# A change to a kernel

A Trainium2 kernel in raw Bass. Each change is traced through the code before it is run; then its result is given, and at the end why.

## The inputs

From the reference program:

~~~python
kernel_name = 'mk_gnn_preln_d4_gnn_r64_5a35c5'
~~~

The reference program's inputs, by name, type and shape:

~~~text
x: float32 [10000, 512]
src: int32 [5000]
dst: int32 [5000]
edge_attr_128: float32 [5000, 128]
edge_type_8: int32 [5000]
edge_weight: float32 [5000]
L0_gnn_W1: float32 [640, 1280]
L0_gnn_b1: float32 [1280]
L0_gnn_W2: float32 [1280, 1280]
L0_gnn_b2: float32 [1280]
L0_gnn_W3: float32 [1792, 640]
L0_gnn_b3: float32 [640]
L0_gnn_W4: float32 [640, 512]
L0_gnn_b4: float32 [512]
L1_gnn_W: float32 [512, 512]
L1_gnn_a_src: float32 [8, 64]
L1_gnn_a_dst: float32 [8, 64]
L1_gnn_et_emb: float32 [8, 8]
L1_gnn_ln_gamma: float32 [512]
L1_gnn_ln_beta: float32 [512]
L2_gnn_W: float32 [512, 512]
L2_gnn_b: float32 [512]
L3_gnn_W_gcn: float32 [512, 128]
L3_gnn_b_gcn: float32 [128]
L3_gnn_W_fc: float32 [512, 128]
L3_gnn_b_fc: float32 [512]
~~~

## The kernel

This version passes the check below. Parts that the changes do not touch are left out, as marked.

~~~python
import concourse.bass as bass
from concourse import mybir
from contextlib import ExitStack
F32 = mybir.dt.float32
F32R = mybir.dt.float32r
I32 = mybir.dt.int32
U32 = mybir.dt.uint32
U16 = mybir.dt.uint16
ALU = mybir.AluOpType
ACT = mybir.ActivationFunctionType
P = 128
NODES = 10000
# ... lines 13 to 15 left out
IN = F + FE
HID = 2 * IN
KF = F // P
KI = IN // P
KH = HID // P
HEADS = 8
HD = F // HEADS
GW = F // 2
HALF = IN // 2
GROUP = 4
NEW = P - 1
ET = 40
# ... lines 28 to 32 left out
ROWS_E = ET * P
# ... lines 34 to 46 left out
def over(ap, shape):
    return ap.broadcast_to(shape)
def layer_norm_stats(dve, rows, st, steps, base, var_ready):
    for i, row in enumerate(rows):
        dve.bn_stats(st["raw"][:, i, :], row).then_inc(steps, 1)
    dve.wait_ge(steps, base + len(rows))
    dve.sem_inc(st["go"], 1)
    for i in range(len(rows)):
        dve.bn_aggr(st["mv"][:, i, :], st["raw"][:, i, :]).then_inc(var_ready, 1)
def layer_norm_std(act, st, eps):
    return act.activation(st["std"][:, :], st["mv"][:, :, 1], ACT.Sqrt, bias=eps[:, 0:1])
# ... lines 58 to 77 left out
    def sem(self, name):
        self.sems.append(self.nc.alloc_semaphore(name))
        return self.sems[-1]
# ... lines 81 to 90 left out
def split_on_act(act, raw, hi, loaded, count, hi_done):
    act.wait_ge(loaded, count)
    act.copy(hi, raw).then_inc(hi_done, 1)
def split_on_dve(dve, raw, hi, lo, hi_done, count, lo_done):
    dve.wait_ge(hi_done, count)
    dve.tensor_tensor(lo, raw, hi.bitcast(F32), ALU.subtract).then_inc(lo_done, 1)
def three(pe, out, a, b, first, last):
    (ah, al), (bh, bl) = a, b
    pe.matmul(out, ah, bh, start=first, stop=False)
    pe.matmul(out, ah, bl, start=False, stop=False)
# ... lines 101 to 108 stand in the diff
    onehot_ready, hist_read, hist_done = sem("a_onehot"), sem("a_hist_read"), sem("a_hist")
    count_ready, root_ready = sem("a_count"), sem("a_root")
# ... lines 111 to 119 stand in the diff
        wgt = sb("wgt", [P, ET])
        emb = sb("emb", [P, HEADS * HEADS])
        hl = sb("hl", [P, 4, ET], I32)
        within = sb("within", [P, ET], I32)
        last = sb("last", [P, ET])
        val = sb("val", [P, ET])
        iota_i = sb("iotai", [P, P], I32)
        iota_f = sb("iotaf", [P, P])
        slot_i = sb("sloti", [P, ET], I32)
        first_i = sb("firsti", [P, ET], I32)
        goes, head_ends, head_i, ends = sb("goes", [P, ET]), sb("headends", [P, ET]), sb("headi", [ET, 1], I32), sb("ends", [ET, 1])
# ... lines 131 to 134 left out
        onehot = sb("onehot", [P, 4, GROUP, P])
        zeros = sb("zeros", [P, 2 * NT])
        ones = sb("ones", [P, 2])
        stt = core.stats(st, "ax")
# ... lines 139 to 145 stand in the diff
        b2c = sb("b2c", [P, KH])
        b2h, b2l = sb("b2h", [P, KH, P], F32R), sb("b2l", [P, KH, P], F32R)
        hist = core.ps(st, "a_hist_ps", [P, 2, 512])
        fold = core.ps(st, "a_fold_ps", [P, 4, 512])
        c2p = core.ps(st, "a_c2_ps", [P, 2, 512])
        by_block = lambda ap: ap.rearrange("p (k n) -> p k n", n=IN)
        X8 = l0["X"][:, :, :, :].rearrange("p b j f -> p (b j) f")
        W3raw = by_block(raw[:, :])
        W3h = by_block(l0["W1h"][:, :, :].rearrange("p k n -> p (k n)"))
        W3l = by_block(l0["W1l"][:, :, :].rearrange("p k n -> p (k n)"))
        W1raw = raw[:, :].rearrange("p (k n) -> p k n", n=HID)
        def blocks(engine, body):
            with engine.Fori(0, KH // 2 - 1) as it:
                for b in range(2):
                    body(it, b, True)
            body(KH // 2 - 1, 0, True)
            body(KH // 2 - 1, 1, False)
        assert 2 * (KH // 2 - 1) == 2 * GROUP
        with nc.Block() as block:
            @block.sync
            def _(sp):
# ... lines 167 to 176 stand in the diff
                                 ).then_inc(w2_loaded[k % 2], 16)
                    if k == 3:
                        sp.wait_ge(w3_lo, 5)
# ... lines 180 to 212 stand in the diff
                        split(*((it, 1) if b == 0 else (it + 1, 0)))
                    act.wait_ge(fold_ready, it * 2 + (b + 1))
                    for h in range(2):
                        act.copy(l0["W23h"][:, it * 2 + b, h * HALF:(h + 1) * HALF],
                                 fold[:, 2 * b + h, 0:HALF]).then_inc(fold_hi, 1)
                with act.Fori(0, KH // 2 - 1) as it:
                    for b in range(2):
                        body(it, b, True)
                act.wait_ge(var_ready, 2 * GROUP)
                layer_norm_std(act, stt, keep["eps"]).then_inc(std_ready, 1)
                body(KH // 2 - 1, 0, True)
                act.wait_ge(norm_ready, 1)
# ... lines 225 to 236 stand in the diff
                pool.iota(slot_i[:, :], [[P, ET]], base=1, channel_multiplier=1).then_inc(iota_ready, 1)
                pool.iota(first_i[:, :], [[1, ET]], base=ROWS_E + 1, channel_multiplier=0).then_inc(iota_ready, 1)
                pool.memset(zeros[:, :], 0.0).then_inc(zero_ready, 1)
                pool.memset(ones[:, :], 1.0).then_inc(ones_ready, 1)
# ... lines 241 to 244 left out
                pool.memset(keep["rows"][:, ROWS_E:], 0).then_inc(zero_ready, 1)
                pool.wait_ge(idx_loaded, 16 * 7)
                pool.sem_inc(go, 1)
                for i, x in enumerate(tiles(l0["X"])):
                    pool.indirect_dma_start(x, None, a["x"][:, :], bass.IndirectOffsetOnAxis(keep["src"][:, i:i + 1], 0),
                                            bounds_check=NODES - 1, oob_is_err=False).then_inc(x_loaded, 16)
            @block.vector
            def _(dve):
                n = 0
                def step(ins):
                    nonlocal n
                    n += 1
# ... lines 257 to 265 stand in the diff
                for k, ids in enumerate((src_i, dst_i)):
                    step(dve.tensor_scalar(hl[:, 2 * k, :], ids[:, :], 2, 127, ALU.logical_shift_right, ALU.bitwise_and))
                    step(dve.tensor_scalar(within[:, :], ids[:, :], GROUP - 1, None, ALU.bitwise_and))
                    step(dve.tensor_scalar(hl[:, 2 * k + 1, :], ids[:, :], 9, 2, ALU.logical_shift_right, ALU.logical_shift_left))
                    step(dve.tensor_tensor(hl[:, 2 * k + 1, :], hl[:, 2 * k + 1, :], within[:, :], ALU.add))
                step(dve.tensor_tensor(last[:, :], dst_i[:, :], nxt_i[:, :], ALU.not_equal))
                step(dve.tensor_tensor(val[:, :], last[:, :], slot_i[:, :], ALU.mult))
                step(dve.tensor_tensor(at_head[:, :], dst_i[:, :], keep["heads"][:, :], ALU.is_equal))
                step(dve.tensor_tensor(move[:, :], first_i[:, :], slot_i[:, :], ALU.subtract))
                step(dve.tensor_tensor(move[:, :], move[:, :], at_head[:, :], ALU.mult))
                step(dve.tensor_tensor(move[:, :], move[:, :], slot_i[:, :], ALU.add))
                step(dve.tensor_tensor(val2[:, :], last[:, :], move[:, :], ALU.mult))
                dve.tensor_tensor(head_ends[:, :], last[:, :], at_head[:, :], ALU.mult).then_inc(ends_ready, 1)
                dve.wait_ge(ends_ready, 1)
# ... lines 280 to 300 stand in the diff
                        split(*((it, 1) if b == 0 else (it + 1, 0)))
                    if stat:
                        dve.bn_stats(stt["raw"][:, bass.ds(g, 1), :].rearrange("p o c -> p (o c)"),
                                     X8[:, bass.ds(g, 1), :].rearrange("p o f -> p (o f)")).then_inc(ln_step, 1)
                    dve.wait_ge(hist_read, g)
                    for q, (part, width) in enumerate(((0, P), (1, NT), (2, P), (3, NT))):
                        cols = over(hl[:, part, bass.ds(g * GROUP, GROUP)].unsqueeze(2), [P, GROUP, width])
                        dve.tensor_tensor(onehot[:, q, :, 0:width], over(iota_f[:, 0:width].unsqueeze(1), [P, GROUP, width]),
                                          cols, ALU.is_equal).then_inc(onehot_ready, 1)
                    dve.wait_ge(onehot_ready, g * 6 + 4)
                    for k, v in enumerate((val, val2)):
                        dve.tensor_tensor(rowed[:, :, k * NT:(k + 1) * NT], onehot[:, 3, :, 0:NT],
                                          over(v[:, bass.ds(g * GROUP, GROUP)].unsqueeze(2), [P, GROUP, NT]),
                                          ALU.mult).then_inc(onehot_ready, 1)
                    for h in range(2):
                        dve.wait_ge(fold_hi, it * 4 + (2 * b + h + 1))
                        dve.tensor_tensor(l0["W23l"][:, it * 2 + b, h * HALF:(h + 1) * HALF], fold[:, 2 * b + h, 0:HALF],
                                          l0["W23h"][:, it * 2 + b, h * HALF:(h + 1) * HALF].bitcast(F32),
                                          ALU.subtract).then_inc(fold_lo, 1)
                fac = keep["fac"][:, :, :]
                def factors(types):
                    if 0 in types:
                        step(dve.memset(fac, 1.0))
                    for k in types:
                        step(dve.tensor_scalar(pick[:, :], typ_i[:, :], float(k), None, ALU.is_equal))
                        step(dve.tensor_tensor(term[:, :, :], over(pick[:, :].unsqueeze(2), [P, ET, HEADS]),
                                               over(emb[:, k * HEADS:(k + 1) * HEADS].unsqueeze(1), [P, ET, HEADS]), ALU.mult))
                        step(dve.tensor_tensor(fac, fac, term[:, :, :], ALU.add))
# ... lines 329 to 335 stand in the diff
                dve.wait_ge(ln_step, 2 * GROUP)
                for i in range(2 * GROUP):
                    dve.bn_aggr(stt["mv"][:, i, :], stt["raw"][:, i, :]).then_inc(var_ready, 1)
# ... lines 339 to 341 left out
                body(KH // 2 - 1, 0, True)
                factors(range(HEADS // 2, HEADS))
                body(KH // 2 - 1, 1, False)
                step(dve.tensor_copy(keep["wgt"][:, :], wgt[:, :]))
# ... lines 346 to 351 stand in the diff
                step(dve.tensor_scalar(far[:, :], keep["has"][:, 0:NT], -FAR, FAR - 1.0, ALU.mult, ALU.add))
                step(dve.memset(keep["slot"][:, :], 1 << 20))
                step(dve.memset(keep["slot2"][:, :], 1 << 20))
                step(dve.memset(keep["dis"][:, NT:NT + 8], 0.0))
                step(dve.memset(keep["has"][:, NT:NT + 8], 0.0))
                step(dve.tensor_tensor(keep["dis2"][:, :], keep["dis"][:, :], keep["dis"][:, :], ALU.mult))
# ... lines 358 to 373 stand in the diff
                    g = it * 2 + b
                    pe.wait_ge(w2_lo, g + 1)
                    pe.wait_ge(fold_lo, it * 4 + (2 * b + 2))
                    for h in range(2):
                        w = slice(h * HALF, (h + 1) * HALF)
                        for k in range(KH):
                            if h == 0 and k % 2 == 0:
                                pe.wait_ge(w3_lo, k // 2 + 1)
                            mm = three(pe, fold[:, 2 * b + h, 0:HALF], (W2h[:, b, k, :], W2l[:, b, k, :]),
                                       (W3h[:, k, w], W3l[:, k, w]), k == 0, k == KH - 1)
                    mm.then_inc(fold_ready, 1)
                    pe.wait_ge(onehot_ready, g * 6 + 6)
                    for j in range(GROUP):
                        pe.matmul(hist[:, 0, 0:NT], onehot[:, 0, j, :], onehot[:, 1, j, 0:NT], start=False, stop=False)
                        mm = pe.matmul(hist[:, 1, 0:2 * NT], onehot[:, 2, j, :], rowed[:, j, :], start=False, stop=False)
                    mm.then_inc(hist_read, 1)
                pe.sem_inc(fold_lo, 4)
# ... lines 391 to 393 left out
                pe.wait_ge(b2_lo, 1)
                for k in range(KH):
                    if k % 2 == 0:
                        pe.wait_ge(w3_lo, k // 2 + 1)
                    for h in range(2):
                        w = slice(h * HALF, (h + 1) * HALF)
# ... lines 400 to 409 stand in the diff
def turn_plan(r, t):
    during = ((0, 1), (2, 3), (4,), ())[t % GROUP]
    return (r, 1, during) if t < GROUP else (r + 1, 0, during)
def layer0_edges(nc, core, a, keep, l0, T0):
    sem = core.sem
# ... lines 415 to 427 left out
    with ExitStack() as st:
        sb = lambda n, s, d=F32: core.sb(st, "b_" + n, s, d)
        X = l0["X"]
        attr = sb("attr", [P, 2, GROUP, FE])
        idx = sb("idx", [P, 2 * GROUP], I32)
        stt = core.stats(st, "b")
        hTh, hTl = sb("hTh", [P, KI, GROUP * P], F32R), sb("hTl", [P, KI, GROUP * P], F32R)
        R = sb("R", [P, GROUP * P])
        Rh, Rl = sb("Rh", [P, KH, GROUP * P], F32R), sb("Rl", [P, KH, GROUP * P], F32R)
# ... lines 437 to 446 left out
        rows16 = keep["rows"]
        SW = (HALF, HALF + 2)
        with nc.Block() as block:
            @block.gpsimd
            def _(pool):
                with pool.Fori(0, ER) as r:
                    pool.tensor_copy(idx[:, :], keep["src"][:, bass.ds(r * (2 * GROUP) + 2 * GROUP, 2 * GROUP)]).then_inc(idx_staged, 1)
                    pool.wait_ge(idx_staged, r + 1)
                    pool.wait_ge(tp_ready, r * (2 * KI) + 2 * KI)
                    pool.sem_inc(go, 1)
                    for i in range(2 * GROUP):
                        pool.indirect_dma_start(X[:, i // GROUP, i % GROUP, :], None, a["x"][:, :],
                                                bass.IndirectOffsetOnAxis(idx[:, i:i + 1], 0),
# ... lines 460 to 464 left out
            def _(sp):
                for b in range(2):
                    sp.dma_start(attr[:, b, :, :], a["attr_win"][:, b, :, :]).then_inc(attr_loaded[b], 16)
                with sp.Fori(0, ER) as r:
                    for t in range(2 * GROUP):
                        if t == 3:
                            sp.wait_ge(tp_ready, r * (2 * KI) + 2 * KI)
# ... lines 472 to 479 left out
            def _(act):
                def root(r):
# ... lines 482 to 488 left out
                def transposed(r, b, chunks):
                    for c in chunks:
# ... lines 491 to 493 left out
                        act.copy(hTh[:, c, :], tp[:, (5 * b + c) % 2, :]).then_inc(hT_hi, 1)
                def hidden(r, b, m):
# ... lines 496 to 500 left out
                    act.activation(R[:, :], hid[:, m % 2, :], ACT.Relu, bias=l0["b1"][:, m:m + 1]).then_inc(relu_ready, 1)
                    act.activation(Rh[:, m, :], hid[:, m % 2, :], ACT.Relu, bias=l0["b1"][:, m:m + 1]).then_inc(hid_hi, 1)
                def carry_out(r, t):
                    act.wait_ge(sum_ready, r * 8 + (t + 1))
                    act.wait_ge(row_ready, r * 8 + (t + 1))
                    act.copy(carry[0:1, 0:HALF], s[0:1, 0, 0:HALF]).then_inc(carry_ready, 1)
                    act.copy(carry[0:1, HALF:IN + 2], s[0:1, 1, 0:HALF + 2]).then_inc(carry_ready, 1)
                def edge_rows(r, t):
                    nr, nb, during = turn_plan(r, t)
                    for h in range(2):
                        act.wait_ge(y_ready[h], r * 8 + (t + 1))
                        act.copy(Yh[:, t % 2, h * HALF:(h + 1) * HALF], y[:, h, 0:HALF]).then_inc(y_hi, 1)
# ... lines 513 to 519 left out
                    act.copy(Yh[0:1, t % 2, :], carry[0:1, :]).then_inc(row_hi, 1)
# ... lines 521 to 540 left out
            def _(dve):
                dve.memset(ones[:, :], 1.0).then_inc(dve_init, 1)
                dve.wait_ge(dve_init, 1)
                dve.tensor_copy(Yh[:, :, IN:IN + 2], over(ones[:, :].unsqueeze(1), [P, 2, 2])).then_inc(dve_init, 1)
                dve.tensor_scalar(Yl[:, :, IN:IN + 2], over(ones[:, :].unsqueeze(1), [P, 2, 2]), 0.0, None, ALU.mult).then_inc(dve_init, 1)
# ... lines 546 to 552 left out
                def transposed(r, b, chunks):
                    for c in chunks:
                        dve.wait_ge(hT_hi, r * 10 + (5 * b + c + 1))
                        dve.tensor_tensor(hTl[:, c, :], tp[:, (5 * b + c) % 2, :], hTh[:, c, :].bitcast(F32),
                                          ALU.subtract).then_inc(tp_free, 1)
                def hidden(r, b, m):
                    dve.wait_ge(hid_hi, r * 20 + (10 * b + m + 1))
                    dve.tensor_tensor(Rl[:, m, :], R[:, :], Rh[:, m, :].bitcast(F32), ALU.subtract).then_inc(hid_lo, 1)
# ... lines 561 to 566 left out
                def sums(r, t):
                    dve.wait_ge(carry_ready, r * 16 + (2 * t + 2))
                    dve.reciprocal(inv[:, :], s[:, 1, HALF:HALF + 1]).then_inc(cnt_inv, 1)
# ... lines 570 to 575 left out
                def edge_rows(r, t):
                    nr, nb, during = turn_plan(r, t)
                    for h in range(2):
                        w = slice(h * HALF, (h + 1) * HALF)
                        dve.wait_ge(y_hi, r * 16 + (2 * t + h + 1))
                        dve.tensor_tensor(Yl[:, t % 2, w], y[:, h, 0:HALF], Yh[:, t % 2, w].bitcast(F32),
                                          ALU.subtract).then_inc(y_out[h], 1)
# ... lines 583 to 585 left out
                    dve.tensor_tensor(Yl[0:1, t % 2, :], carry[0:1, :], Yh[0:1, t % 2, :].bitcast(F32),
                                      ALU.subtract).then_inc(row_ready, 1)
# ... lines 588 to 608 left out
            def _(pe):
                def transpose(r, b, chunks):
                    for c in chunks:
# ... lines 612 to 617 left out
                        for j in range(GROUP):
                            rows = X[:, b, j, c * P:(c + 1) * P] if c < KF else attr[:, b, j, :]
# ... lines 620 to 680 left out
def layer0_nodes(nc, core, a, keep, T0, x1):
    sem = core.sem
# ... lines 683 to 694 left out
    GT = 2 * GROUP
    with ExitStack() as st:
        sb = lambda n, s, d=F32: core.sb(st, "c_" + n, s, d)
        X = sb("X", [P, 2, GROUP, F])
        XB = sb("XB", [P, 2, GROUP, XV])
        G = sb("G", [P, 2, GROUP, IN])
        idx = sb("idx", [P, GT], I32)
# ... lines 702 to 704 left out
        U = sb("U", [P, 2, GROUP, IN])
        R = sb("R", [P, 2, GROUP * P])
        zh, zl = sb("zh", [P, 2, KI, GROUP * P], F32R), sb("zl", [P, 2, KI, GROUP * P], F32R)
        W3h, W3l = sb("W3h", [P, KF, IN], F32R), sb("W3l", [P, KF, IN], F32R)
# ... lines 709 to 713 left out
        W3raw = U[:, 0, :, :]
        W4raw = U[:, 1, :, :].rearrange("p j n -> p (j n)").rearrange("p (k n) -> p k n", k=KI)
        with nc.Block() as block:
            @block.sync
            def _(sp):
# ... lines 719 to 732 left out
                sp.dma_start(W3raw, a["L0_gnn_W3"][0:F, :].rearrange("(k p) n -> p k n", p=P)).then_inc(w3_loaded, 16)
                sp.dma_start(W4raw, a["L0_gnn_W4"].rearrange("(k p) n -> p k n", p=P)).then_inc(w_loaded, 16)
                sp.dma_start(b3[:, :], a["L0_gnn_b3"].rearrange("(k p) -> p k", p=P),
                             allow_slow_non_contiguous=True).then_inc(w_loaded, 16)
                sp.dma_start(b4[:, :], a["L0_gnn_b4"].rearrange("(o n) -> o n", o=1).broadcast_to([P, F])).then_inc(w_loaded, 16)
# ... lines 738 to 775 left out
            def _(pool):
# ... lines 777 to 780 left out
                def round_(r):
                    pool.tensor_copy(idx[:, :], keep["slot"][:, bass.ds(r * GT, GT)]).then_inc(idx_staged, 1)
# ... lines 783 to 785 left out
                    for i in range(GT):
                        pool.indirect_dma_start(G[:, i // GROUP, i % GROUP, :], None, T0[:, :],
                                                bass.IndirectOffsetOnAxis(idx[:, i:i + 1], 0),
                                                bounds_check=ROWS_E - 1, oob_is_err=False).then_inc(run_loaded[i // GROUP], 16)
# ... lines 790 to 795 left out
            def _(act):
                def root(r):
                    act.wait_ge(var_ready, r * GT + GT)
                    layer_norm_std(act, stt, keep["eps"]).then_inc(std_ready, 1)
                def root1(r, b):
                    n = slice(GROUP * b, GROUP * b + GROUP)
                    act.wait_ge(var1_ready, r * GT + (GROUP * b + GROUP))
                    act.activation(one["std"][:, n], one["mv"][:, n, 1], ACT.Sqrt, bias=keep["eps"][:, 0:1]).then_inc(std1_ready, 1)
# ... lines 804 to 808 left out
                def turned_rows(r, chunks):
                    for k in chunks:
                        act.wait_ge(tp_ready, r * TPR + (k + 1))
                        act.copy(hTh[:, k // KF, k % KF, :], tp[:, k % 2, :]).then_inc(hT_hi, 1)
# ... lines 813 to 840 left out
            def _(dve):
# ... lines 842 to 855 left out
                def turned_rows(r, chunks):
                    for k in chunks:
                        dve.wait_ge(hT_hi, r * (2 * KF) + (k + 1))
                        dve.tensor_tensor(hTl[:, k // KF, k % KF, :], tp[:, k % 2, :], hTh[:, k // KF, k % KF, :].bitcast(F32),
                                          ALU.subtract).then_inc(tp_free, 1)
                def hidden(r, b, chunks):
                    for c in chunks:
                        k = KI * b + c
                        dve.wait_ge(z_hi, r * (4 * KI) + (2 * k + 2))
                        dve.tensor_tensor(zl[:, b, c, :], R[:, k % 2, :], zh[:, b, c, :].bitcast(F32),
                                          ALU.subtract).then_inc(tp_free, 1)
# ... lines 867 to 896 left out
                def scale1(r, b):
                    n = slice(GROUP * b, GROUP * b + GROUP)
                    dve.wait_ge(std1_ready, r * 2 + (b + 1))
                    dve.reciprocal(XB[:, b, :, F:F + 1], one["std"][:, n].unsqueeze(2)).then_inc(rstd1_ready, 1)
# ... lines 901 to 946 left out
            def _(pe):
# ... lines 948 to 974 left out
                def second(r, b, j):
                    t = GROUP * b + j
                    if j == 0:
                        pe.wait_ge(tp_free, r * TPR + (2 * KF + KI * b + KI + 2))
# ... lines 979 to 1001 left out
def layer1_messages(nc, core, a, keep, x1, msg, logit):
    sem = core.sem
# ... lines 1004 to 1006 left out
    x_loaded = [[sem(f"d_x{b}{n}") for n in ("src", "dst")] for b in range(2)]
# ... lines 1008 to 1013 left out
    with ExitStack() as st:
        sb = lambda n, s, d=F32: core.sb(st, "d_" + n, s, d)
        X = sb("X", [P, 2, 2, GROUP, XV])
        idx = sb("idx", [P, 2, 2 * GROUP], I32)
# ... lines 1018 to 1030 left out
        with nc.Block() as block:
# ... lines 1032 to 1069 left out
            def _(act):
# ... lines 1071 to 1076 left out
                def turned(g, b, q, chunks, used):
# ... lines 1078 to 1081 left out
                    for c in chunks:
                        k = KF * q + c
                        act.wait_ge(tp_ready, g * 8 + (k + 1))
                        act.copy(hTh[:, 2 if q else b, c, :], tp[:, k % 2, :]).then_inc(hT_hi, 1)
# ... lines 1086 to 1095 left out
                with act.Fori(0, ER) as r:
                    for b in range(2):
# ... lines 1098 to 1111 left out
                        act.copy(flat[:, :], proj[0:HEADS, :]).then_inc(flat_out, 1)
# ... lines 1113 to 1117 left out
            def _(dve):
                def turned(g, b, q, chunks):
                    for c in chunks:
# ... lines 1121 to 1123 left out
                        dve.tensor_tensor(hTl[:, at, c, :], tp[:, k % 2, :], hTh[:, at, c, :].bitcast(F32),
                                          ALU.subtract).then_inc(tp_free, 1)
# ... lines 1126 to 1214 left out
    return dve.tensor_tensor(heads[:, :, :], over(keep["heads"][:, :].unsqueeze(1), [P, ET, ET]),
                             over(keep["dst"][:, 0:ET].unsqueeze(2), [P, ET, ET]), ALU.is_equal)
def layer1_softmax(nc, core, a, keep, logit, match):
    sem = core.sem
# ... lines 1219 to 1221 left out
    with ExitStack() as st:
# ... lines 1223 to 1228 left out
        rows = core.ps(st, "s_rows_ps", [P, 512])
        rowsv = rows[:, 0:ET * HEADS].rearrange("p (t h) -> p t h", h=HEADS)
        with nc.Block() as block:
            @block.sync
            def _(sp):
                sp.dma_start(ids[:, :], a["dst_flat"].broadcast_to([HEADS, ROWS_E])).then_inc(loaded, 16)
# ... lines 1235 to 1247 left out
            def _(act):
                for g in range(EG):
                    act.wait_ge(turned, g + 1)
                    act.copy(L[:, g * 512:(g + 1) * 512], turn[0:HEADS, g % 4, :]).then_inc(flat, 1)
# ... lines 1252 to 1254 left out
            def _(dve):
                dve.memset(same[:, 0:1], 0).then_inc(same_ready, 1)
                dve.memset(same[:, ROWS_E:ROWS_E + 1], 0).then_inc(same_ready, 1)
                for g in range(EG):
                    w = slice(g * GROUP, (g + 1) * GROUP)
                    dve.tensor_tensor(match[:, w, :], keep["rows"][:, g * (GROUP * P):(g + 1) * (GROUP * P)].rearrange("p (j q) -> p j q", q=P),
                                      over(keep["dst"][:, w].unsqueeze(2), [P, GROUP, P]), ALU.is_equal).then_inc(built, 1)
                dve.wait_ge(loaded, 16)
                dve.tensor_tensor(same[:, 1:ROWS_E], ids[:, 1:ROWS_E], ids[:, 0:ROWS_E - 1], ALU.is_equal).then_inc(same_ready, 1)
                dve.wait_ge(same_ready, 3)
                dve.wait_ge(flat, EG)
                dve.tensor_tensor_scan(top[:, :], same[:, 0:ROWS_E], L[:, :], 0.0, ALU.mult, ALU.max).then_inc(fwd_done, 1)
                dve.wait_ge(fwd_done, 1)
                dve.tensor_tensor_scan(top[:, ::-1], same[:, ROWS_E:0:-1], top[:, ::-1], 0.0, ALU.mult, ALU.max).then_inc(bwd_done, 1)
                dve.wait_ge(bwd_done, 1)
                dve.tensor_tensor(L[:, :], L[:, :], top[:, :], ALU.subtract).then_inc(shifted, 1)
                dve.wait_ge(back, 1)
                dve.tensor_copy(logit[:, :, :], rowsv).then_inc(out_done, 1)
def layer1_sums(nc, core, a, keep, msg, prob, match, T1):
    sem = core.sem
# ... lines 1275 to 1279 left out
    with ExitStack() as st:
# ... lines 1281 to 1284 left out
        heads = sb("heads", [P, ET, ET], F32R)
# ... lines 1286 to 1290 left out
        with nc.Block() as block:
            @block.sync
            def _(sp):
# ... lines 1294 to 1298 left out
                sp.dma_start(T1[ROWS_E:ROWS_T, :], T[0:ET, 0, :]).then_inc(stored[0], 16)
# ... lines 1300 to 1302 left out
            def _(act):
                with act.Fori(0, EG) as g:
                    for j in range(GROUP):
# ... lines 1306 to 1308 left out
                        act.copy(Yh[:, j, :], Y[:, j, 0, :]).then_inc(y_hi, 1)
# ... lines 1310 to 1323 left out
            def _(dve):
                dve.memset(prob[0:1, :, :], 0.0).then_inc(init, 1)
                dve.memset(zeros[:, :], 0.0).then_inc(init, 1)
                head_matrix(dve, keep, heads).then_inc(init, 1)
                def split(g, j):
                    dve.wait_ge(y_hi, g * GROUP + (j + 1))
                    dve.tensor_tensor(Yl[:, j, :], Y[:, j, 0, :], Yh[:, j, :].bitcast(F32), ALU.subtract).then_inc(y_lo, 1)
                def normed(out, acc, n, rows):
                    dve.tensor_scalar(den[0:rows, :], acc[0:rows, 1, GW:GW + HEADS], 1e-10, None, ALU.add).then_inc(den_step, 1)
                    dve.wait_ge(den_step, n * 2 + 1)
                    dve.reciprocal(inv[0:rows, :], den[0:rows, :]).then_inc(den_step, 1)
# ... lines 1335 to 1387 left out
def layer1_nodes(nc, core, a, keep, x1, T1, x2):
    sem = core.sem
# ... lines 1390 to 1399 left out
    with ExitStack() as st:
        sb = lambda n, s, d=F32: core.sb(st, "n_" + n, s, d)
        X = sb("X", [P, RX, GROUP, XV])
# ... lines 1403 to 1414 left out
        with nc.Block() as block:
            @block.sync
            def _(sp):
# ... lines 1418 to 1421 left out
                sp.dma_start(gamma[:, :], a["L1_gnn_ln_gamma"].rearrange("(o n) -> o n", o=1).broadcast_to([P, F])).then_inc(w_loaded, 16)
                sp.dma_start(beta[:, :], a["L1_gnn_ln_beta"].rearrange("(o n) -> o n", o=1).broadcast_to([P, F])).then_inc(w_loaded, 16)
# ... lines 1424 to 1458 left out
            def _(act):
# ... lines 1460 to 1472 left out
                def root(g, s, var, std):
                    act.wait_ge(var, GROUP * g + GROUP)
                    act.activation(s["std"][:, both(g)], s["mv"][:, both(g), 1], ACT.Sqrt, bias=keep["eps"][:, 0:1]).then_inc(std, 1)
# ... lines 1476 to 1502 left out
            def _(dve):
# ... lines 1504 to 1538 left out
                def scale3(g):
# ... lines 1540 to 1543 left out
                    dve.tensor_tensor(O[:, g % 2, :, F + 2:F + 3], three_["rstd"][:, n].unsqueeze(2),
                                      keep["dis"][:, GROUP * g:GROUP * g + GROUP].unsqueeze(2), ALU.mult).then_inc(o_step, 1)
# ... lines 1546 to 1574 left out
def layer2_edges(nc, core, a, keep, x2, match, T2):
    sem = core.sem
# ... lines 1577 to 1584 left out
    with ExitStack() as st:
        sb = lambda n, s, d=F32: core.sb(st, "f_" + n, s, d)
        X = sb("X", [P, ET, XW])
        zeros = sb("zeros", [P, HW])
        heads = sb("heads", [P, ET, ET], F32R)
# ... lines 1590 to 1595 left out
        with nc.Block() as block:
            @block.sync
            def _(sp):
# ... lines 1599 to 1602 left out
                sp.dma_start(T2[ROWS_E:ROWS_T, :], T[0:ET, 0, 0:F + 2]).then_inc(stored[0], 16)
# ... lines 1604 to 1614 left out
            def _(act):
# ... lines 1616 to 1621 left out
                for t in range(ET):
                    act.wait_ge(h_ready, t + 1)
                    act.wait_ge(row_ready, t + 1)
                    act.copy(Yh[:, t % GROUP, :], X[:, t, :]).then_inc(y_hi, 1)
# ... lines 1626 to 1628 left out
            def _(dve):
# ... lines 1630 to 1634 left out
                def split(t):
                    dve.wait_ge(y_hi, t + 1)
                    dve.tensor_tensor(Yl[:, t % GROUP, :], X[:, t, :], Yh[:, t % GROUP, :].bitcast(F32), ALU.subtract).then_inc(y_lo, 1)
# ... lines 1638 to 1644 left out
                head_matrix(dve, keep, heads).then_inc(init, 1)
# ... lines 1646 to 1683 left out
def layer2_nodes(nc, core, a, keep, x2, T2, x3, out):
    sem = core.sem
# ... lines 1686 to 1697 left out
    with ExitStack() as st:
        sb = lambda n, s, d=F32: core.sb(st, "g_" + n, s, d)
        X = sb("X", [P, RING, GROUP, XW])
# ... lines 1701 to 1706 left out
        idx = sb("idx", [P, 2, GROUP], I32)
# ... lines 1708 to 1724 left out
        with nc.Block() as block:
            @block.sync
            def _(sp):
                def load(it, u):
                    sp.dma_start(X[:, u, :, :], group_rows(x2, it * RING + u, XW)).then_inc(x_loaded[u], 16)
                def body(it, u):
# ... lines 1731 to 1746 left out
                sp.dma_start(bias[:, :], a["L2_gnn_b"].rearrange("(o n) -> o n", o=1).broadcast_to([P, F])).then_inc(w_loaded, 16)
                sp.dma_start(Wf[:, :], a["WfT"]).then_inc(w_loaded, 16)
                sp.dma_start(bg[:, :], a["L3_gnn_b_gcn"].rearrange("(p o) -> p o", o=1)).then_inc(w_loaded, 16)
                sp.dma_start(bf[:, :], a["L3_gnn_b_fc"].rearrange("(o n) -> o n", o=1).broadcast_to([P, F])).then_inc(w_loaded, 16)
# ... lines 1751 to 1757 left out
            def _(pool):
# ... lines 1759 to 1773 left out
                def body(it, u):
# ... lines 1775 to 1786 left out
            def _(act):
# ... lines 1788 to 1799 left out
                def body(it, u):
# ... lines 1801 to 1822 left out
            def _(dve):
# ... lines 1824 to 1861 left out
                def body(it, u):
# ... lines 1863 to 1903 left out
            def _(pe):
# ... lines 1905 to 1918 left out
                def body(it, u):
# ... lines 1920 to 1935 left out
def layer3_edges(nc, core, a, keep, x3, match, out):
    sem = core.sem
# ... lines 1938 to 1951 left out
    with ExitStack() as st:
        sb = lambda n, s, d=F32: core.sb(st, "h_" + n, s, d)
        X = sb("X", [P, ET, F])
# ... lines 1955 to 1962 left out
        heads = sb("heads", [P, ET, ET], F32R)
# ... lines 1964 to 1981 left out
        with nc.Block() as block:
# ... lines 1983 to 1987 left out
            def _(pool):
                def rows(g):
# ... lines 1990 to 2032 left out
            def _(act):
                def root(g, b):
# ... lines 2035 to 2049 left out
                def body(g, b, turn, norm):
# ... lines 2051 to 2075 left out
            def _(dve):
# ... lines 2077 to 2105 left out
                def body(g, b, turn, norm):
# ... lines 2107 to 2146 left out
            def _(pe):
# ... lines 2148 to 2169 left out
                def body(g, b, following, norm):
# ... lines 2171 to 2208 left out
def program(nc, a, out, stop_after=9):
    core = Core(nc)
    with core.whole:
        outer = core.whole
        keep = {
            "src": core.sb(outer, "src", [P, ET + 2 * GROUP], I32), "dst": core.sb(outer, "dstk", [P, ET + 2 * GROUP], I32),
            "rows": core.sb(outer, "rows", [P, ROWS_E + GROUP * P], U16), "fac": core.sb(outer, "fac", [P, ET, HEADS]),
            "wgt": core.sb(outer, "wgt", [P, ET]), "ident": core.sb(outer, "ident", [P, P]), "eps": core.sb(outer, "eps", [P, 1]),
            "slot": core.sb(outer, "slot", [P, NT + 8], I32), "slot2": core.sb(outer, "slot2", [P, NT + 8], I32),
            "heads": core.sb(outer, "heads", [P, ET], I32), "goes": core.sb(outer, "goes", [P, ET], I32),
# ... lines 2219 to 2230 left out
        with ExitStack() as w:
            l0 = {"W1h": core.sb(w, "W1h", [P, KI, HID], F32R), "W1l": core.sb(w, "W1l", [P, KI, HID], F32R),
                  "W23h": core.sb(w, "W23h", [P, KH, IN], F32R), "W23l": core.sb(w, "W23l", [P, KH, IN], F32R),
                  "b1": core.sb(w, "b1", [P, KH]), "c2": core.sb(w, "c2", [P, IN]),
# ... lines 2235 to 2261 left out
def lay_out(inputs, np):
# ... lines 2263 to 2271 left out
    dst, src = np.asarray(inputs["dst"]), np.asarray(inputs["src"])
# ... lines 2273 to 2276 left out
    after = np.concatenate([nxt[1:, :ET], nxt[1:2, 1:]])
    after[0] = dw[0]
# ... lines 2279 to 2306 left out
~~~

## The check

Each version is built for the chip and then run in the instruction-level simulator with its race detector on. The run must end, and the outputs must be finite and agree with the reference within bounds. A version can fail by a data race, a semaphore race, a deadlock, NaN or inf, wrong values, a read of memory that it has not written, or a refusal by the build. The simulator fills memory that was never written with NaN and refuses most reads of bytes that still belong to an earlier tile.

## Change 1, to the kernel above

~~~diff
--- before.py
+++ after.py
@@ -101,8 +101,10 @@
     return pe.matmul(out, al, bh, start=False, stop=last)
 def prepare(nc, core, a, keep, l0):
     sem = core.sem
-    idx_loaded, small_loaded, w1_loaded, rows_loaded, packed = (sem("a_" + n) for n in ("idx", "small", "w1", "rows", "packed"))
+    idx_loaded, small_loaded, w1_loaded, packed = (sem("a_" + n) for n in ("idx", "small", "w1", "packed"))
+    rows_loaded = [sem("a_rows0"), sem("a_rows1")]
     w3_loaded = [sem(f"a_w3p{q}") for q in range(5)]
+    b2_loaded = sem("a_b2")
     w2_loaded = [sem("a_w2l0"), sem("a_w2l1")]
     go, ends_ready, ends_done, ones_ready = sem("a_go"), sem("a_ends"), sem("a_endsdone"), sem("a_ones")
     iota_ready, zero_ready, ident_ready, dve_step = sem("a_iota"), sem("a_zero"), sem("a_ident"), sem("a_dve")
@@ -111,9 +113,10 @@
     w3_hi, w3_lo, w2_hi, w2_lo, w1_hi, w1_lo, b2_hi, b2_lo = (
         sem("a_" + n) for n in ("w3hi", "w3lo", "w2hi", "w2lo", "w1hi", "w1lo", "b2hi", "b2lo"))
     x_loaded, ln_step, var_ready, std_ready, norm_ready, x_normed = (sem("a_" + n) for n in ("x", "lnstep", "var", "std", "norm", "xnormed"))
-    fold_ready, fold_hi, fold_lo, c2_ready = sem("a_fold"), sem("a_fold_hi"), sem("a_fold_lo"), sem("a_c2")
+    fold_ready, fold_hi, fold_lo, c2_ready, c2_out = (sem("a_" + n) for n in ("fold", "fold_hi", "fold_lo", "c2", "c2out"))
     assert EG == KH
-    QR = ROWS_E // 4
+    QR = 2 * GROUP * P
+    NQ = ROWS_E // QR
     with ExitStack() as st:
         sb = lambda n, s, d=F32: core.sb(st, "a_" + n, s, d)
         dst_i, nxt_i, src_i, typ_i = (sb(n, [P, ET], I32) for n in ("dst", "nxt", "src", "typ"))
@@ -139,7 +142,7 @@
         found = sb("found", [P, NT])
         far = sb("far", [P, NT])
         root = sb("root", [P, NT])
-        rows32 = onehot[:, :, :, :].rearrange("p a j q -> p (a j q)")[:, 0:QR].bitcast(I32)
+        rows32 = onehot[:, :, :, :].rearrange("p (b a) j q -> p b (a j q)", b=2).bitcast(I32)
         raw = sb("raw", [P, KI * HID])
         W2m = sb("W2m", [P, 2, KH, P])
         W2h, W2l = sb("W2h", [P, 2, KH, P], F32R), sb("W2l", [P, 2, KH, P], F32R)
@@ -167,10 +170,23 @@
                 for q in range(5):
                     sp.dma_start(W3raw[:, 2 * q:2 * q + 2, :], a["L0_gnn_W3"][F + 2 * P * q:F + 2 * P * (q + 1), :]
                                  .rearrange("(k p) n -> p k n", p=P)).then_inc(w3_loaded[q], 16)
-                for q in range(4):
-                    if q:
-                        sp.wait_ge(packed, q)
-                    sp.dma_start(rows32, a["dst_row"][:, q * QR:(q + 1) * QR].broadcast_to([P, QR])).then_inc(rows_loaded, 16)
+                for k in range(2):
+                    sp.dma_start(W2m[:, k, :, :], a["W2T"][:, k * P:(k + 1) * P].rearrange("(k p) m -> p k m", p=P)
+                                 ).then_inc(w2_loaded[k], 16)
+                for tile, n in ((dst_i, "dst_win"), (nxt_i, "dst_next"), (src_i, "src_count"), (typ_i, "type_win"),
+                                (keep["src"], "src_win"), (keep["dst"], "dst_wide")):
+                    sp.dma_start(tile[:, :], a[n]).then_inc(idx_loaded, 16)
+                sp.dma_start(keep["heads"][:, :], a["dst_win"][0:1, :].broadcast_to([P, ET])).then_inc(idx_loaded, 16)
+                sp.dma_start(head_i[:, :], a["dst_win"][0:1, :].rearrange("o t -> t o"), allow_slow_non_contiguous=True).then_inc(small_loaded, 16)
+                sp.dma_start(wgt[:, :], a["weight_win"]).then_inc(small_loaded, 16)
+                sp.dma_start(emb[:, :], a["L1_gnn_et_emb"].rearrange("(o k) h -> o (k h)", o=1).broadcast_to([P, HEADS * HEADS])
+                             ).then_inc(small_loaded, 16)
+                for q in range(NQ):
+                    if q >= 2:
+                        sp.wait_ge(packed, q - 1)
+                    sp.dma_start(rows32[:, q % 2, :], a["dst_row"][:, q * QR:(q + 1) * QR].broadcast_to([P, QR])).then_inc(rows_loaded[q % 2], 16)
+                sp.dma_start(l0["b1"][:, :], a["L0_gnn_b1"].rearrange("(k p) -> p k", p=P),
+                             allow_slow_non_contiguous=True).then_inc(small_loaded, 16)
                 for k in range(2, KH):
                     sp.wait_ge(w2_lo, k - 1)
                     sp.dma_start(W2m[:, k % 2, :, :], a["W2T"][:, k * P:(k + 1) * P].rearrange("(k p) m -> p k m", p=P)
@@ -180,33 +196,17 @@
                         sp.dma_start(W1raw, a["L0_gnn_W1"].rearrange("(k p) n -> p k n", p=P)).then_inc(w1_loaded, 16)
             @block.scalar
             def _(act):
-                act.dma_start(dst_i[:, :], a["dst_win"]).then_inc(idx_loaded, 16)
-                act.dma_start(nxt_i[:, :], a["dst_next"]).then_inc(idx_loaded, 16)
-                act.dma_start(src_i[:, :], a["src_count"]).then_inc(idx_loaded, 16)
-                act.dma_start(typ_i[:, :], a["type_win"]).then_inc(idx_loaded, 16)
-                act.dma_start(keep["src"][:, :], a["src_win"]).then_inc(idx_loaded, 16)
-                act.dma_start(keep["dst"][:, :], a["dst_wide"]).then_inc(idx_loaded, 16)
-                act.dma_start(keep["heads"][:, :], a["dst_win"][0:1, :].broadcast_to([P, ET])).then_inc(idx_loaded, 16)
-                act.dma_start(head_i[:, :], a["dst_win"][0:1, :].rearrange("o t -> t o"), allow_slow_non_contiguous=True).then_inc(small_loaded, 16)
-                act.dma_start(wgt[:, :], a["weight_win"]).then_inc(small_loaded, 16)
-                act.dma_start(emb[:, :], a["L1_gnn_et_emb"].rearrange("(o k) h -> o (k h)", o=1).broadcast_to([P, HEADS * HEADS])
-                              ).then_inc(small_loaded, 16)
                 act.dma_start(b2c[:, :], a["L0_gnn_b2"].rearrange("(k p) -> p k", p=P),
-                              allow_slow_non_contiguous=True).then_inc(small_loaded, 16)
-                act.dma_start(l0["b1"][:, :], a["L0_gnn_b1"].rearrange("(k p) -> p k", p=P),
-                              allow_slow_non_contiguous=True).then_inc(small_loaded, 16)
-                for k in range(2):
-                    act.dma_start(W2m[:, k, :, :], a["W2T"][:, k * P:(k + 1) * P].rearrange("(k p) m -> p k m", p=P)
-                                  ).then_inc(w2_loaded[k], 16)
-                act.wait_ge(small_loaded, 80)
+                              allow_slow_non_contiguous=True).then_inc(b2_loaded, 16)
+                act.wait_ge(b2_loaded, 16)
                 act.copy(b2h[:, :, :], over(b2c[:, :].unsqueeze(2), [P, KH, P])).then_inc(b2_hi, 1)
                 def split(it, b):
                     act.wait_ge(w2_loaded[b], it * 16 + 16)
                     act.copy(W2h[:, b, :, :], W2m[:, b, :, :]).then_inc(w2_hi, 1)
-                split(0, 0)
                 for q in range(5):
                     act.wait_ge(w3_loaded[q], 16)
                     act.copy(W3h[:, 2 * q:2 * q + 2, :], W3raw[:, 2 * q:2 * q + 2, :]).then_inc(w3_hi, 1)
+                split(0, 0)
                 def body(it, b, more):
                     if more:
                         act.wait_ge(fold_ready, it * 2 + b)
@@ -225,12 +225,16 @@
                 for i, x in enumerate(tiles(l0["X"])):
                     relu_norm(act, x, x, stt, i).then_inc(x_normed, 1)
                 body(KH // 2 - 1, 1, False)
-                act.wait_ge(count_ready, 1)
-                act.activation(root[:, :], found[:, :], ACT.Sqrt).then_inc(root_ready, 1)
                 act.wait_ge(w1_loaded, 16)
                 act.wait_ge(hist_done, 1)
                 for k in range(KI):
                     act.copy(l0["W1h"][:, k, :], W1raw[:, k, :]).then_inc(w1_hi, 1)
+                    if k == 0:
+                        act.wait_ge(count_ready, 1)
+                        act.activation(root[:, :], found[:, :], ACT.Sqrt).then_inc(root_ready, 1)
+                act.wait_ge(c2_ready, 1)
+                for h in range(2):
+                    act.copy(l0["c2"][:, h * HALF:(h + 1) * HALF], c2p[:, h, 0:HALF]).then_inc(c2_out, 1)
             @block.gpsimd
             def _(pool):
                 pool.iota(iota_i[:, :], [[1, P]], base=0, channel_multiplier=0).then_inc(iota_ready, 1)
@@ -257,9 +261,20 @@
                     ins.then_inc(dve_step, 1)
                     dve.wait_ge(dve_step, n)
                 def spread(q):
-                    dve.wait_ge(rows_loaded, 16 * (q + 1))
-                    dve.tensor_copy(keep["rows"][:, q * QR:(q + 1) * QR], rows32).then_inc(packed, 1)
+                    dve.wait_ge(rows_loaded[q % 2], 16 * (q // 2 + 1))
+                    dve.tensor_copy(keep["rows"][:, q * QR:(q + 1) * QR], rows32[:, q % 2, :]).then_inc(packed, 1)
                 step(dve.memset(keep["eps"][:, :], EPS))
+                def split(it, b):
+                    dve.wait_ge(w2_hi, it * 2 + (b + 1))
+                    dve.tensor_tensor(W2l[:, b, :, :], W2m[:, b, :, :], W2h[:, b, :, :].bitcast(F32), ALU.subtract).then_inc(w2_lo, 1)
+                dve.wait_ge(b2_hi, 1)
+                dve.tensor_tensor(b2l[:, :, :], over(b2c[:, :].unsqueeze(2), [P, KH, P]), b2h[:, :, :].bitcast(F32),
+                                  ALU.subtract).then_inc(b2_lo, 1)
+                for q in range(5):
+                    dve.wait_ge(w3_hi, q + 1)
+                    dve.tensor_tensor(W3l[:, 2 * q:2 * q + 2, :], W3raw[:, 2 * q:2 * q + 2, :],
+                                      W3h[:, 2 * q:2 * q + 2, :].bitcast(F32), ALU.subtract).then_inc(w3_lo, 1)
+                split(0, 0)
                 dve.wait_ge(iota_ready, 3)
                 dve.wait_ge(idx_loaded, 16 * 7)
                 step(dve.tensor_copy(iota_f[:, :], iota_i[:, :]))
@@ -280,21 +295,8 @@
                 step(dve.tensor_tensor(goes[:, :], last[:, :], head_ends[:, :], ALU.subtract))
                 step(dve.tensor_scalar(goes[:, :], goes[:, :], -FAR, FAR, ALU.mult, ALU.add))
                 step(dve.tensor_tensor(keep["goes"][:, :], dst_i[:, :], goes[:, :], ALU.add))
-                spread(0)
-                dve.wait_ge(b2_hi, 1)
-                dve.tensor_tensor(b2l[:, :, :], over(b2c[:, :].unsqueeze(2), [P, KH, P]), b2h[:, :, :].bitcast(F32),
-                                  ALU.subtract).then_inc(b2_lo, 1)
-                spread(1)
-                def split(it, b):
-                    dve.wait_ge(w2_hi, it * 2 + (b + 1))
-                    dve.tensor_tensor(W2l[:, b, :, :], W2m[:, b, :, :], W2h[:, b, :, :].bitcast(F32), ALU.subtract).then_inc(w2_lo, 1)
-                split(0, 0)
-                for q in range(5):
-                    dve.wait_ge(w3_hi, q + 1)
-                    dve.tensor_tensor(W3l[:, 2 * q:2 * q + 2, :], W3raw[:, 2 * q:2 * q + 2, :],
-                                      W3h[:, 2 * q:2 * q + 2, :].bitcast(F32), ALU.subtract).then_inc(w3_lo, 1)
-                    if q in (1, 3):
-                        spread(q // 2 + 2)
+                for q in range(NQ):
+                    spread(q)
                 def body(it, b, more, stat=False):
                     g = it * 2 + b
                     if more:
@@ -329,7 +331,8 @@
                     if HEADS - 1 in types:
                         step(dve.tensor_tensor(fac, fac, over(wgt[:, :].unsqueeze(2), [P, ET, HEADS]), ALU.mult))
                 dve.wait_ge(x_loaded, 16 * 2 * GROUP)
-                dve.wait_ge(packed, 4)
+                dve.wait_ge(packed, NQ)
+                dve.wait_ge(small_loaded, 64)
                 with dve.Fori(0, KH // 2 - 1) as it:
                     for b in range(2):
                         body(it, b, True, True)
@@ -346,6 +349,12 @@
                 step(dve.memset(keep["wgt"][0:1, :], 0.0))
                 dve.wait_ge(hist_done, 1)
                 dve.tensor_scalar(found[:, :], hist[:, 0, 0:NT], 1.0, None, ALU.add).then_inc(count_ready, 1)
+                def split1(chunks):
+                    for k in chunks:
+                        dve.wait_ge(w1_hi, k + 1)
+                        dve.tensor_tensor(l0["W1l"][:, k, :], W1raw[:, k, :], l0["W1h"][:, k, :].bitcast(F32),
+                                          ALU.subtract).then_inc(w1_lo, 1)
+                split1(range(KI))
                 dve.wait_ge(root_ready, 1)
                 step(dve.reciprocal(keep["dis"][:, 0:NT], root[:, :]))
                 step(dve.tensor_scalar(keep["has"][:, 0:NT], hist[:, 1, 0:NT], 0.0, None, ALU.is_gt))
@@ -358,16 +367,10 @@
                 step(dve.tensor_tensor(keep["dish"][:, :], keep["dis"][:, :], keep["has"][:, :], ALU.mult))
                 step(dve.tensor_tensor(keep["slot"][:, 0:NT], hist[:, 1, 0:NT], far[:, :], ALU.add))
                 step(dve.tensor_tensor(keep["slot2"][:, 0:NT], hist[:, 1, NT:2 * NT], far[:, :], ALU.add))
-                for k in range(KI):
-                    dve.wait_ge(w1_hi, k + 1)
-                    dve.tensor_tensor(l0["W1l"][:, k, :], W1raw[:, k, :], l0["W1h"][:, k, :].bitcast(F32),
-                                      ALU.subtract).then_inc(w1_lo, 1)
                 dve.wait_ge(ends_done, 1)
+                dve.wait_ge(c2_out, 2)
                 step(dve.tensor_scalar(ends[:, :], c2p[0:ET, 1, 400:401], -FAR, FAR, ALU.mult, ALU.add))
                 step(dve.tensor_tensor(keep["head_goes"][:, :], head_i[:, :], ends[:, :], ALU.add))
-                dve.wait_ge(c2_ready, 1)
-                for h in range(2):
-                    step(dve.tensor_copy(l0["c2"][:, h * HALF:(h + 1) * HALF], c2p[:, h, 0:HALF]))
             @block.tensor
             def _(pe):
                 def body(it, b, more):
@@ -400,10 +403,10 @@
                         mm = three(pe, c2p[:, h, 0:HALF], (b2h[:, k, :], b2l[:, k, :]), (W3h[:, k, w], W3l[:, k, w]),
                                    k == 0, k == KH - 1)
                 mm.then_inc(c2_ready, 1)
+                blocks(pe, body)
                 pe.wait_ge(ends_ready, 1)
                 pe.wait_ge(ones_ready, 1)
                 pe.matmul(c2p[0:ET, 1, 400:402], head_ends[:, :], ones[:, :], start=True, stop=True).then_inc(ends_done, 1)
-                blocks(pe, body)
                 pe.matmul(hist[:, 0, 0:NT], zeros[:, 0:P], zeros[:, 0:NT], start=False, stop=True)
                 mm = pe.matmul(hist[:, 1, 0:2 * NT], zeros[:, 0:P], zeros[:, 0:2 * NT], start=False, stop=True)
                 mm.then_inc(hist_done, 1)
~~~

### Trace

1. Hunks in order.
 - Semaphores: `rows_loaded` becomes two, `b2_loaded` and `c2_out` are new.
 - `QR = 2 * GROUP * P` = 1024, `NQ` = 5120/1024 = 5.
 - `rows32` becomes two halves of `onehot`.
 - SP takes over the W2m 0/1, index, small and `b1` loads, and runs five row loads.
 - ACT keeps only the `b2c` DMA; its `split(0, 0)` moves behind the W3 copies.
 - ACT's tail: root moves inside the W1 loop; ACT now copies `c2p` to `l0["c2"]`.
 - DVE: b2, W3 and `split(0, 0)` move to the front, the `spread` calls are grouped, waits become `packed` NQ and `small_loaded` 64.
 - DVE: the W1 subtraction moves before `root_ready`; the c2 copies leave.
 - PE: the head-ends matmul into `c2p[0:ET, 1, 400:402]` moves behind `blocks(pe, body)`.

2. Shapes of `rows32`. `onehot` is `[P, 4, GROUP, P]`, 2048 fp32 per partition. `"p (b a) j q -> p b (a j q)"` with b=2 gives a=2 and 2·4·128 = 1024 elements a half, contiguous, equal to QR. The bitcast is 4 to 4 bytes. Five slices of 1024 cover `keep["rows"]` columns 0 to 5119, and the pool memset writes from `ROWS_E` on. The copy from int32 to uint16 is the one already used.

3. Row ring by hand. q=0 and q=1 are issued without a wait. q=2 reuses half 0 after `sp.wait_ge(packed, q - 1)` = 1, which is spread(0). q=3 waits for 2, which is spread(1) on half 1. q=4 waits for 3, which is spread(2) on half 0. DVE waits `16 * (q // 2 + 1)`: 16, 16, 32, 32, 48. Could increments of two DMAs mix on one semaphore? The Trainium skill's DMA page warns that two DMAs in flight on one semaphore can fill each other's count; here half 0's second DMA is issued only after `packed` 1, itself after the 16 was seen. Each semaphore has one DMA in flight, so the counts are exact.

4. `onehot` afterwards: DVE writes it in `body`, after `dve.wait_ge(packed, NQ)` = 5, and all five DMAs landed before their spreads. No row data is overwritten early.

5. Other DMA counts. `idx_loaded`: six tiles in the loop plus `heads` is 7, matching `16 * 7` on DVE and pool. `small_loaded`: head_i, wgt, emb, b1 is 4·16 = 64, matching the DVE wait. The removed ACT wait of 80 covered wgt, emb, head_i, b2c and b1. Who now covers their readers? `b2c` has `act.wait_ge(b2_loaded, 16)` before `b2h`, and DVE's read follows `b2_hi`. `wgt` and `emb` are read in `factors`, whose printed calls stand behind the new wait; `head_i` is read at the very end; `b1` is for later blocks. Some lines before the second half of `factors` are left out, but they too come after the Fori, thus behind that wait.

6. SP blocking. The row loop holds SP at q=2 until spread(0). DVE reaches spread(0) after b2, five W3 pieces, `split(0, 0)`, iota and the index steps. These need W3 loads, W2m[0] and the index DMAs, all issued earlier on SP, `b2c` from ACT's own queue, and pool iotas. ACT's W3 copies and `split(0, 0)` wait only on those loads, so nothing there waits on a later SP DMA. After `packed` 3 SP issues the last row piece and `b1`, then W2m k=2 on `w2_lo` 1, already given.

7. Does ACT's moved `split(0, 0)` keep the w2 chain? DVE order is five `w3_hi` waits, then `w2_hi` 1; ACT's order agrees. First body trip: ACT passes `fold_ready` 0, splits (0,1) to `w2_hi` 2; DVE's body does its split to `w2_lo` 2; SP issues k=3, also waiting `w3_lo` 5, already met. In trip it=0, b=1, ACT waits `fold_ready` 1 and `w2_loaded[0]` 32, which k=2 supplies. The last body is called with `False` and splits nothing. The W2m semaphores count one load in flight each, as the reissue follows `w2_lo`.

8. `raw` reuse: W1raw lands after `w3_lo` 5. ACT's W3raw reads precede `w3_hi`, which precedes each `w3_lo`, so both readers are finished.

9. PE: c2 chain, `c2_ready`, `blocks`, then the `ends_ready` and `ones_ready` waits, the head-ends matmul, the hist closers with `hist_done`. `ends_ready` comes from DVE before any spread, so it cannot depend on PE. The matmul has start=True in c2p bank 1, columns 400-401; the c2 group in columns 0 to 319 is complete, and the Trainium skill's PSUM page says such a flag clears bits and not data, so c2 survives.

10. Bank conflict on c2p bank 1? ACT reads it in `act.copy(l0["c2"]..., c2p[:, h, 0:HALF])`, whose own wait is only `c2_ready`, raised before the head-ends matmul. But ACT has already passed `act.wait_ge(hist_done, 1)`, carried by a matmul issued after the head-ends one. The TensorE page states that matmuls start and complete in program order, so the write is over. That closes ACT against PE.

11. ACT against DVE on the same bank: DVE's `c2p[0:ET, 1, 400:401]` read stands behind `ends_done` 1 and the new `dve.wait_ge(c2_out, 2)`, two increments from the two copies. The reads cannot meet. DVE's hist reads are in other banks.

12. Tail cycle. DVE: `hist_done`, found with `count_ready`, then `split1(range(KI))` on `w1_hi` 1 to 5, then `root_ready`. ACT: W1h k=0 (`w1_hi` 1), waits `count_ready` (given before DVE blocks on W1), root, k=1..4. Then `c2_ready`, copies. DVE gets 5, finds `root_ready` 1, continues to `c2_out`. No cycle closes.

13. W1h and W1l overlay W3h and W3l. ACT and DVE both write after `hist_done`, after PE's last read of W3. DVE's reads of W1raw follow `w1_hi`, itself behind `w1_loaded`.

14. Step numbering: `n` follows the calls, so two fewer `step` calls leave each wait consistent; the moved subtractions use their own semaphores. `split` on DVE is defined before its first use. W3l's writes precede PE's `w3_lo` waits. Three more semaphores and unchanged buffers give no visible space issue.

15. Weighing: every moved load keeps a counted wait, the ring has one DMA per semaphore in flight, and the tail orders close. The riskiest new access is ACT's read of c2p bank 1 beside the moved head-ends matmul; `act.wait_ge(hist_done, 1)` closes it, and `dve.wait_ge(c2_out, 2)` closes the DVE side. The forecast is that the version passes.

Verdict before the run: it passes the check (chance of passing: 88 in 100).

### Result

The version passed the check. It also gave the right result on a Trainium2 chip.

## Why change 1 passed

A near version failed with a data race:

~~~text
PsumBankConflict: PSUM bank conflict (core 0): DVE READ(a_c2_ps) and the earlier Activation READ(a_c2_ps) both use PSUM bank 7, partitions 0-31, and nothing orders them: the earlier instruction is Activation instruction #54 and engine DVE is only synchronized with Activation instructions through #52.
Prior Instruction I-203 : ACT TensorCopy out=[dt.float32@c2_set+320:[[640, 128], [1, 320]]] in=[dt.float32@a_c2_ps_set+512:[[1024, 128], [1, 320]]]  update:S[a_c2out]++1
[cut]
~~~

From that version to this one:

~~~diff
--- before.py
+++ after.py
@@ -369,4 +369,5 @@
                 step(dve.tensor_tensor(keep["slot2"][:, 0:NT], hist[:, 1, NT:2 * NT], far[:, :], ALU.add))
                 dve.wait_ge(ends_done, 1)
+                dve.wait_ge(c2_out, 2)
                 step(dve.tensor_scalar(ends[:, :], c2p[0:ET, 1, 400:401], -FAR, FAR, ALU.mult, ALU.add))
                 step(dve.tensor_tensor(keep["head_goes"][:, :], head_i[:, :], ends[:, :], ALU.add))
~~~

The likeliest break was PSUM bank 1 of `c2p`. ACT now runs `act.copy(l0["c2"][:, h * HALF:(h + 1) * HALF], c2p[:, h, 0:HALF])`, while DVE reads `c2p[0:ET, 1, 400:401]` in the same bank. Before the change both reads were DVE instructions on one in-order queue, so no two engines met there.

The deciding rule is in the PSUM skill page: two engines may not access one bank and quadrant at once, reads against reads included, even at disjoint columns. The message applies it. Without `dve.wait_ge(c2_out, 2)` it reports the DVE read of `a_c2_ps` against the earlier ACT read of offset 512, the h = 1 copy. That copy is Activation instruction #54, and DVE was synchronized only through #52. `ends_done` orders DVE after PE's matmul but not after ACT's two `c2p` copies, and `w1_hi` covers ACT only up to its W1 copies. The added wait for 2 requires both copies to complete.

ACT against PE is kept apart by `act.wait_ge(hist_done, 1)`: that increment rides on a matmul issued after the head-ends one, and matmuls complete in program order. The row ring holds because each `rows_loaded` semaphore has one DMA in flight, gated by `sp.wait_ge(packed, q - 1)`.

The trace in hindsight. Step 11 decided it, naming `dve.wait_ge(c2_out, 2)` as what keeps the two reads apart; the near version's message confirms it. Step 7 has one false detail: "SP issues k=3, also waiting w3_lo 5". The k = 3 W2m load is issued first, and `sp.wait_ge(w3_lo, 5)` stands after it, gating the W1raw load. The recounts hold: 4·16 = 64 for `small_loaded`, 7 index loads, 5 row pieces of 1024, two fewer `step` calls, three more semaphores. The pass settles in the simulator the tail order of step 12 and the W1/W3 reuse of steps 8 and 13; the chip run gave the right result too. Step 5 noted left-out lines before the second `factors` call and placed them after the loop.

To carry over. When a PSUM evacuation moves to another engine, check every remaining reader of that bank and quadrant for a semaphore ordering it against the new engine, since read against read at disjoint columns also conflicts.
